# A change to a kernel

A Trainium2 kernel in raw Bass. Each change is traced through the code before it is run; then its result is given, and at the end why.

## The inputs

The reference program's inputs, by name, type and shape:

~~~text
x: float32 [4, 512, 128]
ctx_1024: float32 [4, 154, 128]
g_xattn: float32 [2]
g_ffn: float32 [2]
L0_xattn_Wq: float32 [128, 128]
L0_xattn_bq: float32 [128]
L0_xattn_Wk: float32 [128, 128]
L0_xattn_bk: float32 [128]
L0_xattn_Wv: float32 [128, 128]
L0_xattn_bv: float32 [128]
L0_xattn_Wo: float32 [128, 128]
L0_xattn_bo: float32 [128]
L0_ffn_w_gate: float32 [384, 128]
L0_ffn_w_up: float32 [384, 128]
L0_ffn_w_down: float32 [128, 384]
L1_xattn_Wq: float32 [128, 128]
L1_xattn_bq: float32 [128]
L1_xattn_Wk: float32 [128, 128]
L1_xattn_bk: float32 [128]
L1_xattn_Wv: float32 [128, 128]
L1_xattn_bv: float32 [128]
L1_xattn_Wo: float32 [128, 128]
L1_xattn_bo: float32 [128]
L1_ffn_wf: float32 [128, 128]
L1_ffn_uf: float32 [128, 128]
L1_ffn_bf: float32 [128]
L1_ffn_wi: float32 [128, 128]
L1_ffn_ui: float32 [128, 128]
L1_ffn_bi: float32 [128]
L1_ffn_wc: float32 [128, 128]
L1_ffn_uc: float32 [128, 128]
L1_ffn_bc: float32 [128]
L1_ffn_wo: float32 [128, 128]
L1_ffn_uo: float32 [128, 128]
L1_ffn_bo: float32 [128]
L1_ffn_in_c: float32 [128]
~~~

## The kernel

This version passes the check below. Parts that the changes do not touch are left out, as marked.

~~~python
from contextlib import ExitStack
import numpy as np
import concourse.bass as bass
from concourse import mybir
F32 = mybir.dt.float32
F32R = mybir.dt.float32r
I16 = mybir.dt.int16
U16 = mybir.dt.uint16
ALU = mybir.AluOpType
ACT = mybir.ActivationFunctionType
AX = mybir.AxisListType
P = 128
B, T, C = 4, 512, 128
TT = T // P
S = 154
H, D = 16, 8
G, J = 4, 4
NF = 3
TAIL0 = S - 32
OWN = P - TAIL0
SCALE = float(D) ** -0.5
EPS = 1e-5
NEG = -2.0 ** 126
QMAX = 32767.0
WMAX = 7.0
SMIN = 1e-12
NBLK = 36
PARTS = 4
SLOTS = 20
TILES = H + G
ROUNDS = 6
EARLY, LAST = 3, 13
PRING = 8
SRING = 2
MRING = 3
FRING = SRING + MRING + 2
WQ, WV, WO = 0, 1, 2
WL1 = 3
WF, UF, WI, UI, WC, UC, WOUT, UOUT = range(6, 14)
NW = 14
BQ, BF, BI, BC, INC, BK = 0, 2, 3, 4, 5, 6
NCOL = BK + 2 * G
RV, RO, RFO, RG = 0, 2, 4, 5
def max_units(layer):
    units = []
    for qt in range(TT):
        heads, keys = (J, P) if layer == 1 and qt == 0 else (J // 2, S)
        units += [(qt, h, heads, keys) for h in range(0, H, heads)]
    return units
UNITS = [max_units(0), max_units(1)]
def units_at(layer, i, slot):
    n = len(UNITS[layer])
    share = lambda k: range(n * k // (EARLY + LAST), n * (k + 1) // (EARLY + LAST))
    taken = []
    if slot < LAST and 0 <= i + 1 < B:
        first = 0 if (i, slot) == (-1, 0) else slot + EARLY
        taken += [(i + 1, u) for k in range(first, slot + EARLY + 1) for u in share(k)]
    if slot >= SLOTS - EARLY and i + 2 < B:
        taken += [(i + 2, u) for u in share(slot - SLOTS + EARLY)]
    return taken
def units_before(n):
    return sum(len(UNITS[m // B]) for m in range(n))
PE_PLAN = [(1, "tail0", -1), (3, "tail1", -1), (4, "pre", 2), (6, "q", 2), (7, "round0", 0), (8, "wo", -1),
# ... lines 64 to 68 left out
ACT_PLAN = [(5, "pre", 2), (6, "q", 2), (14, "top", 1), (16, "post", -1),
            (5, "step0", "first"), (7, "step1", "first"), (9, "step2", "first"),
            (17, "step0", "second"), (18, "step1", "second"), (19, "step2", "second")]
DVE_PLAN = [(0, "stat pre", 2), (3, "pre", 2), (3, "div0", -1), (3, "div1", -1), (5, "div2", -1), (6, "div3", -1),
            (7, "q", 2), (8, "wo", -1), (9, "stat post", -1), (13, "top", 1), (14, "post", -1), (16, "amax", -1),
            (10, "step", "first"), (19, "step", "second")]
STEPS = {(3, "first"): 0, (3, "second"): 1, (4, "first"): 2, (4, "second"): 3}
MISC_USERS = ("wo", "pre", "q", "post", "top")
WEIGHTS_AT = (0, B, 3)
def ahead(layer):
    return 1 + layer
def planned(plan, layer, i, slot):
    for at, what, shift in plan:
        if at != slot:
            continue
        if what.startswith(("step", "state")):
            if layer == 1 and (i, shift) in STEPS:
                yield what, STEPS[i, shift]
        elif i + shift in range(ahead(layer) if shift == 2 else 0, B) and (layer == 0 or what != "amax"):
            yield what, i + shift
def norm_order():
    order = []
    for layer in range(2):
        for i in range(-2, B + 1):
            order += [(kind, layer, b) for kind, b in (("pre", i + 2), ("post", i - 1)) if 0 <= b < B]
    return order
NORMS = norm_order()
# ... lines 96 to 98 left out
    for layer in range(2):
# ... lines 100 to 109 left out
def program(nc, x, w, wkr, ctxT, tailT, wffn, cols, rows, consts, masks, out):
    with ExitStack() as ctx:
        def sb(name, shape, dt=F32):
            return ctx.enter_context(nc.sbuf_tensor("sb_" + name, shape, dt))
        def bank(name):
            return ctx.enter_context(nc.psum_tensor("ps_" + name, [P, 512], F32))
        def sem(name):
            return ctx.enter_context(nc.semaphore(name))
# ... lines 118 to 120 left out
        tail_sb = sb("tail", [P, B, P])
# ... lines 122 to 125 left out
        cols_sb = sb("cols", [P, NCOL])
        lcols = sb("lcols", [P, 2 * G])
        hcols = sb("hcols", [P, NCOL])
        rows_sb = sb("rows", [P, 6, C])
        tg = sb("tg", [P, 4])
        bog = sb("bog", [P, 2, C])
        bvt = sb("bvt", [P, 2, C])
        consts_sb = sb("consts", [P, P + 3])
        ident = consts_sb[:, 0:P]
        own = consts_sb[:, P:P + 1]
        lowrow = consts_sb[:, P + 1:P + 2]
        keyrow = consts_sb[:, P + 2:P + 3]
        cmask = sb("cmask", [P, 2 * P + 32])
        identr = sb("identr", [P, P], F32R)
        maskr = sb("maskr", [P, 2 * P + 32], F32R)
        maskM, maskT, maskE = maskr[:, 0:P], maskr[:, P:2 * P], maskr[:, 2 * P:2 * P + 32]
        ones = sb("ones", [P, P])
        onesr = sb("onesr", [1, P], F32R)
# ... lines 144 to 151 left out
        K4 = sb("K4", [P, G, B, S], F32R)
        KT = sb("KT", [P, B, G, P], F32R)
        V4 = sb("V4", [P, B, G, J, 32])
        VT = sb("VT", [P, B, G, 64])
# ... lines 156 to 165 left out
        sc = sb("sc", [P, 5, 4])
        cst = sb("cst", [P, T])
        with ExitStack() as stretch:
            def sb_here(name, shape, dt=F32):
                return stretch.enter_context(nc.sbuf_tensor("sb_" + name, shape, dt))
            Q4 = [sb_here(f"Q4{n}", [P, G, T], F32R) for n in range(3)]
            Kd = [sb_here(f"Kd{n}", [P, G, J, S], F32R) for n in range(2)]
            qh = sb_here("qh", [P, 2, T], F32R)
            pr = sb_here("pr", [P, PRING, T])
            oq = sb_here("oq", [P, 2, T // 32, 2, 16])
            oc = sb_here("oc", [P, T // 32, 2, 2, D])
            oT = sb_here("oT", [P, T])
            gt = sb_here("gt", [P, 3, T])
# ... lines 179 to 184 left out
        with ExitStack() as stretch:
            def sb_here(name, shape, dt=F32):
                return stretch.enter_context(nc.sbuf_tensor("sb_" + name, shape, dt))
            s16 = sb_here("s16", [P, B, NF, T], U16)
            u16 = sb_here("u16", [P, B, NF, T], I16)
            uf = sb_here("uf", [P, B, NF, T])
            gf = sb_here("gf", [P, B, NF, T])
            g16 = sb_here("g16", [P, B, NF, T], I16)
            n16 = sb_here("n16", [P, B, T], I16)
            xq = sb_here("xq", [P, B, T])
        score = [bank(f"score{n}") for n in range(SRING)]
        top = [bank(f"top{n}") for n in range(MRING)]
        pv = [bank(f"pv{n}") for n in range(2)]
        misc = bank("misc")
        fbank = score + top + pv
        ybank = score + pv
# ... lines 201 to 204 left out
        const_r = sem("const_r")
        gates = sem("gates")
        lcol_r = sem("lcol_r")
        bias_r = sem("bias_r")
        ones_r, half_r = sem("ones_r"), sem("half_r")
        bfo_r = sem("bfo_r")
        q4_clear, kd_clear = sem("q4_clear"), sem("kd_clear")
        zero_r = sem("zero_r")
        misc_full = sem("misc_full")
        kmm, vmm = sem("kmm"), sem("vmm")
        kf_r, kh_r, k4_r = sem("kf_r"), sem("kh_r"), sem("k4_r")
        kd_r = sem("kd_r")
        kt_r = sem("kt_r")
# ... lines 218 to 221 left out
        q_in = [sem(f"q_in{n}") for n in range(3)]
        m_in = [sem(f"m_in{n}") for n in range(3)]
        top_r, top_red = sem("top_r"), sem("top_red")
        nmh_r, nms_r, nmT_r = sem("nmh_r"), sem("nms_r"), sem("nmT_r")
        score_r, exp_r, pv_r = sem("score_r"), sem("exp_r"), sem("pv_r")
# ... lines 227 to 244 left out
        def misc_read(name):
            kind = name[0]
            if kind in ("pre", "post"):
                return xnT_r, norm_no[name] + 1
            if kind == "q":
                return ql_r, B * name[1] + name[2] + 1
            if kind == "top":
                return nmT_r, B * name[1] + name[2] + 1
            if kind == "wo":
                return res_r, B * name[1] + name[2] + 1
            if kind == "w":
                return wT_r, name[1] + 1
            return (gtop_r if kind == "gt" else smax_r), name[1] + 1
        block = ctx.enter_context(nc.Block())
        def fill_misc(pe, name):
            if use[name] > 0:
                pe.wait_ge(*misc_read(misc_uses[use[name] - 1]))
        def weight(n):
            return wsb[:, n, :]
        @block.sync
        def _(sp):
            xd = x.rearrange("b (t p) c -> p b t c", p=P)
            sp.dma_start(xr[:, 0:TT, :], xd[:, 0]).then_inc(x_in[0], 16)
            sp.dma_start(wsb[:, 0:WL1, :], w[:, 0:WL1, :]).then_inc(w_in, 16)
            sp.dma_start(ctx_sb[:, :, :], ctxT).then_inc(k_in, 16)
            sp.dma_start(wkr_sb[:, 0, :, :], wkr[:, 0]).then_inc(k_in, 16)
            sp.dma_start(tail_sb[:, :, :], tailT).then_inc(tail_in, 16)
            for b in range(1, B):
                sp.dma_start(xr[:, TT * b:TT * b + TT, :], xd[:, b]).then_inc(x_in[b], 16)
            sp.dma_start(wf_sb[:, :, :], wffn).then_inc(wf_in, 16)
            sp.dma_start(wsb[:, WL1:NW, :], w[:, WL1:NW, :]).then_inc(wl_in, 16)
            sp.dma_start(wkr_sb[:, 1, :, :], wkr[:, 1]).then_inc(wl_in, 16)
            sp.dma_start(cmask[:, :], masks).then_inc(mask_in, 16)
            def queries(layer, b):
                n = B * layer + b
                sp.wait_ge(q4_clear, 3 * layer + min(b, 2) + 1)
                if n >= 3:
                    sp.wait_ge(score_r, TILES * (n - 2))
                for a, (src, ready) in enumerate(((qh, qh_r), (ql, ql_r), (qh, qh_r))):
                    sp.wait_ge(ready, n + 1)
                    sp.dma_start(Q4[n % 3][a:P:PARTS, :, :].bitcast(F32),
                                 src[:, n % 2, :].bitcast(F32)).then_inc(q_in[n % 3], 16)
            def tops(layer, b):
                n = B * layer + b
                sp.wait_ge(nmT_r, n + 1)
                for a in range(2):
                    sp.dma_start(Q4[n % 3][3 + PARTS * a:P:32, :, :].bitcast(F32),
                                 nmT[16 * a:16 * a + 16, n % 2, :].bitcast(F32)).then_inc(m_in[n % 3], 16)
            for layer in range(2):
                for b in range(ahead(layer)):
                    queries(layer, b)
                for i in range(-1, B + 1):
                    if ahead(layer) <= i + 2 < B:
                        queries(layer, i + 2)
                    if 0 <= i + 1 < B:
                        tops(layer, i + 1)
            od = out.rearrange("b (t p) c -> p b t c", p=P)
            for b in range(B):
                sp.wait_ge(out_r, b + 1)
                sp.dma_start(od[:, b], xr[:, TT * b:TT * b + TT, :]).then_inc(out_in, 16)
            sp.wait_ge(out_in, 16 * B)
        @block.gpsimd
        def _(pool):
            chained = [0]
            chain = ctx.enter_context(nc.semaphore("pool_chain"))
            def link(ins):
                chained[0] += 1
                ins.then_inc(chain, 1)
                pool.wait_ge(chain, chained[0])
            pool.memset(half[:, :], -0.5).then_inc(half_r, 1)
            def clear(layer):
                if layer == 1:
                    pool.wait_ge(o_r, B)
                    for b in range(3):
                        pool.memset(Q4[(B + b) % 3][:, :, :].bitcast(F32), 0.0).then_inc(q4_clear, 1)
                    pool.wait_ge(n3_r, B)
                for n in range(2):
                    pool.memset(Kd[n][:, :, :, :].bitcast(F32), 0.0).then_inc(kd_clear, 1)
            def keys_late():
                for g in range(G):
                    for part in range(2):
                        k = 2 * (G + g) + part
                        pool.wait_ge(kf_r, k - 2 * G + 1)
                        pool.wait_ge(kh_r, k + 1)
                        if k == 2 * G:
                            pool.wait_ge(score_r, TILES * B)
                        dst = K4[:, g, 2 * part:2 * part + 2, :].rearrange("p b s -> p (b s)")
                        pool.tensor_tensor(dst, kf[:, k % 2, :], kh[:, k % 2, :].bitcast(F32), ALU.subtract)\
                            .then_inc(k4_r, 1)
            def diagonal(layer, b):
                n = B * layer + b
                pool.wait_ge(top_r, units_before(n - 1))
                for j in range(J):
                    q = slice(32 * j, 32 * j + 32)
                    ins = pool.tensor_scalar(Kd[n % 2][q, :, j, :], K4[q, :, b, :].bitcast(F32), keyrow[q, 0:1], 1.0,
                                             ALU.mult, ALU.mult)
                    if j < J - 1:
                        link(ins)
                ins.then_inc(kd_r, 1)
                pool.wait_ge(kd_r, n + 1)
            def tail_keys(layer):
                pool.wait_ge(k4_r, 8 * layer + 8)
                for j in range(J):
                    q = slice(32 * j, 32 * j + 32)
                    ins = pool.tensor_copy(KT[q, :, :, 32 * j:32 * j + 32],
                                           K4[q, :, :, TAIL0:S].rearrange("p g b s -> p b g s"))
                    if j < J - 1:
                        link(ins)
                ins.then_inc(kt_r, 1)
                pool.wait_ge(kt_r, layer + 1)
# ... lines 355 to 393 left out
            def biased(layer, b):
                n = B * layer + b
                if n >= 2:
                    pool.wait_ge(res_r, n - 1)
                if layer == 1:
                    pool.wait_ge(x2_r, b + 1)
                else:
                    pool.wait_ge(x_in[b], 16)
                pool.wait_ge(bias_r, 4)
                for t in range(TT):
                    ins = pool.tensor_tensor(xg[:, n % 2, t, :], xr[:, TT * b + t, :], bog[:, layer, :], ALU.add)
                ins.then_inc(xg_r, 1)
            def root(k):
                pool.wait_ge(mv_r, k + 1)
                pool.tensor_scalar(var[:, k % 4, :], mv[:, k % 4, :, 1], EPS, 1.0, ALU.add, ALU.mult).then_inc(var_r, 1)
                pool.wait_ge(var_r, k + 1)
                pool.tensor_tensor(rstd[:, k % 4, :], var[:, k % 4, :], half[:, :], ALU.pow).then_inc(rstd_r, 1)
            pool.wait_ge(half_r, 1)
            clear(0)
            for layer in range(2):
                root(norm_no["pre", layer, 0])
                root(norm_no["pre", layer, 1])
                if layer == 0:
                    for n in (1, 2):
                        pool.memset(Q4[n][:, :, :].bitcast(F32), 0.0).then_inc(q4_clear, 1)
                    frames()
                    values(0)
# ... lines 421 to 435 left out
        def _(act):
            act.dma_start(consts_sb[:, :], consts).then_inc(small_in, 16)
            act.dma_start(cols_sb[:, :], cols).then_inc(small_in, 16)
            act.dma_start(rows_sb[:, :, :], rows.partition_broadcast(P)).then_inc(small_in, 16)
            act.wait_ge(small_in, 48)
            act.activation(tg[:, :], rows_sb[:, RG, 0:4], ACT.Tanh).then_inc(gates, 1)
            act.activation(hcols[:, :], cols_sb[:, :], ACT.Copy, scale=0.5)
            def copy_k(layer):
                for g in range(G):
                    for part in range(2):
# ... lines 446 to 453 left out
                        act.activation(kh[:, k % 2, :], kbank[k % len(kbank)][:, 0:2 * S], ACT.Identity, bias=lcols[:, col:col + 1],
                                       scale=lowrow).then_inc(kh_r, 1)
            def copy_v(layer):
                for t in range(2):
                    act.wait_ge(vmm, 2 * layer + t + 1)
                    act.activation(vf[:, t, :], pv[t][:, :], ACT.Copy).then_inc(vf_r, 1)
            def diagonal(layer, b):
                n = B * layer + b
                act.wait_ge(k4_r, 8 * layer + 8)
                act.wait_ge(kd_clear, 2 * layer + n % 2 + 1)
                for j in range(J):
                    q = slice(32 * j, 32 * j + 32)
                    ins = act.activation(Kd[n % 2][q, :, j, :], K4[q, :, b, :].bitcast(F32), ACT.Copy, scale=keyrow[q, 0:1])
                ins.then_inc(kd_r, 1)
            def copy_normed(kind, layer, b):
                act.wait_ge(misc_full, use[kind, layer, b] + 1)
                if kind == "pre":
                    if (layer, b) != (0, 0):
                        act.wait_ge(qh_r, B * layer + b)
                    dst = xnT[:, :]
                else:
                    dst = pnT[:, b, :]
                    if layer == 1:
                        act.wait_ge(n16_r, B)
                act.activation(dst, misc[:, :], ACT.Copy).then_inc(xnT_r, 1)
            def copy_q(layer, b):
                n = B * layer + b
                act.wait_ge(misc_full, use["q", layer, b] + 1)
                if n >= 2:
                    act.wait_ge(q_in[(n - 2) % 3], 3 * 16 * ((n - 2) // 3 + 1))
                act.activation(qh[:, n % 2, :], misc[:, :], ACT.Identity,
                               bias=cols_sb[:, BQ + layer:BQ + layer + 1]).then_inc(qh_r, 1)
            def copy_top(layer, b):
                n = B * layer + b
                act.wait_ge(misc_full, use["top", layer, b] + 1)
                if n >= 2:
                    act.wait_ge(m_in[(n - 2) % 3], 2 * 16 * ((n - 2) // 3 + 1))
                act.activation(nmT[:, n % 2, :], misc[0:32, :], ACT.Copy).then_inc(nmT_r, 1)
            def exps(layer, b, t):
                k = TILES * (B * layer + b) + t
                act.wait_ge(score_r, k + 1)
                if k >= PRING:
                    m, old = divmod(k - PRING, TILES)
                    act.wait_ge(pv_r, ROUNDS * m + (old // 4 + 1 if old < H else ROUNDS))
                q0 = P if layer == 1 and t >= H else 0
                act.activation(pr[:, k % PRING, q0:T], score[k % SRING][:, q0:T], ACT.Exp, scale=SCALE).then_inc(exp_r, 1)
            def gate_of(b, k):
                act.wait_ge(gmm, 3 * b + k + 1)
                if b > 0:
                    act.wait_ge(c_r, b + 2)
                bias = (hcols[:, BF:BF + 1], hcols[:, BI:BI + 1], cols_sb[:, BC:BC + 1])[k]
                act.activation(gt[:, k, :], top[k][:, :], ACT.Tanh, bias=bias, scale=(0.5, 0.5, 1.0)[k]).then_inc(gt_r, 1)
            copy_normed("pre", 0, 0)
            copy_q(0, 0)
            act.wait_ge(lcol_r, 1)
            copy_k(0)
            for layer in range(2):
# ... lines 511 to 516 left out
                if layer == 0:
                    diagonal(0, 0)
                    copy_v(0)
                    diagonal(0, 1)
                    act.activation(identr[:, :], ident[:, :], ACT.Copy).then_inc(const_r, 1)
                    act.wait_ge(mask_in, 16)
                    act.activation(maskr[:, :], cmask[:, :], ACT.Copy).then_inc(const_r, 1)
                for i in range(-1, B + 1):
                    for slot in range(SLOTS):
# ... lines 526 to 536 left out
                        if (layer, i, slot) == WEIGHTS_AT:
                            for k in range(3):
                                n = min(4, 9 - 4 * k)
                                act.wait_ge(misc_full, use["w", k] + 1)
                                act.activation(wfT[:, 4 * k:4 * k + n, :], misc[:, 0:n * P], ACT.Copy).then_inc(wT_r, 1)
                if layer == 0:
                    def up16(c):
                        act.wait_ge(sc_r, 2)
                        act.activation(u16[:, c, :, :], uf[:, c, :, :], ACT.Copy, scale=sc[:, 1, 2:3]).then_inc(u16_r, 1)
                    for t in range(24):
                        act.wait_ge(fmm, t + 1)
                        dst = uf if t < 12 else gf
                        act.activation(dst[:, t % 12 // 3, t % 3, :], fbank[t % FRING][:, :], ACT.Copy).then_inc(fev, 1)
                        if t in (19, 21):
                            up16((t - 19) // 2)
                    up16(2)
                    up16(3)
                    for c in range(B):
                        act.wait_ge(g16_r, c + 1)
                        act.wait_ge(sc_r, 3)
                        act.activation(gf[:, c, :, :], g16[:, c, :, :], ACT.Tanh, scale=sc[:, 2, 3:4]).then_inc(th_r, 1)
                        if c > 0:
                            act.wait_ge(th_r, c + 1)
# ... lines 560 to 563 left out
                    for c in range(1, B):
                        act.wait_ge(sc_r, 4)
                        act.activation(g16[:, c, :, :], gf[:, c, :, :], ACT.Copy, scale=sc[:, 3, 3:4]).then_inc(n2a_r, 1)
                    for c in range(1, B):
                        act.wait_ge(n3_r, c + 1)
                        act.activation(gf[:, c, :, :], g16[:, c, :, :], ACT.Copy, scale=sc[:, 4, 1:2]).then_inc(xo_r, 1)
            for b in range(B):
                act.wait_ge(ymm, b + 1)
                act.activation(yt[:, b, :, :], ybank[b][:, :], ACT.Tanh).then_inc(y_r, 1)
        @block.tensor
        def _(pe):
            def keys(layer):
                if layer == 1:
                    pe.wait_ge(wl_in, 32)
                for g in range(G):
                    for part in range(2):
                        k = 2 * (G * layer + g) + part
                        if k >= len(kbank):
                            pe.wait_ge(k4_r if layer == 0 else kh_r, k - len(kbank) + 1)
                        pe.matmul(kbank[k % len(kbank)][:, 0:2 * S], wkr_sb[:, layer, g, :],
                                  ctx_sb[:, 2 * part:2 * part + 2, :], start=True, stop=True).then_inc(kmm, 1)
            def values(layer):
                pe.wait_ge(tail_in, 16)
                pe.wait_ge(*((w_in, 16) if layer == 0 else (wl_in, 32)))
                for t in range(2):
                    for b in range(B):
                        keys = (ctx_sb[:, b, 0:P], tail_sb[:, b, :])[t]
                        ins = pe.matmul(pv[t][:, P * b:P * b + P], keys, weight(WL1 * layer + WV), start=True, stop=True)
                    ins.then_inc(vmm, 1)
            def turn_normed(kind, layer, b):
                k = norm_no[kind, layer, b]
                pe.wait_ge(xn_r, k + 1)
                fill_misc(pe, (kind, layer, b))
                for t in range(TT):
                    ins = pe.transpose(misc[:, P * t:P * t + P], xn[:, kind == "post", t, :], ident[:, :])
                ins.then_inc(misc_full, 1)
            def project_q(layer, b):
                pe.wait_ge(xnT_r, norm_no["pre", layer, b] + 1)
                fill_misc(pe, ("q", layer, b))
                pe.matmul(misc[:, :], weight(WL1 * layer + WQ), xnT[:, :], start=True, stop=True).then_inc(misc_full, 1)
            def scores_for_top(layer, b, u):
                n = B * layer + b
                k = units_before(n) + u
                if u == 0:
                    pe.wait_ge(q_in[n % 3], 3 * 16 * (n // 3 + 1))
                    pe.wait_ge(kd_r, n + 1)
                if k >= MRING:
                    pe.wait_ge(top_red, k - MRING + 1)
                qt, h0, heads, keys = UNITS[layer][u]
                masked = layer == 1 and qt < 2
                ps = top[k % MRING]
                g, j = h0 // J, h0 % J
                cols = ps[:, 0:keys * heads].rearrange("p (h k) -> p h k", h=heads)
                ins = pe.matmul(cols, Q4[n % 3][:, g, P * qt:P * qt + P], Kd[n % 2][:, g, j:j + heads, 0:keys],
                                start=True, stop=not masked, skip_group_check=True)
                if masked:
                    lo = 0 if qt == 0 else P
                    ins = pe.matmul(cols[:, :, lo:keys], identr[:, :],
                                    maskM[:, 0:keys - lo].unsqueeze(1).to_broadcast([P, heads, keys - lo]),
                                    start=False, stop=True, skip_group_check=True)
                ins.then_inc(top_r, 1)
            def turn_top(layer, b):
                n = B * layer + b
                pe.wait_ge(nms_r, n + 1)
                fill_misc(pe, ("top", layer, b))
                for t in range(TT):
                    ins = pe.transpose(misc[0:32, P * t:P * t + P],
                                       nms[:, t, :, :, :].rearrange("p a j g -> p (a j g)").bitcast(F32), ident[:, :])
                ins.then_inc(misc_full, 1)
            def scores(layer, b, t):
# ... lines 634 to 636 left out
                    pe.wait_ge(m_in[n % 3], 2 * 16 * (n // 3 + 1))
                if k >= SRING:
                    pe.wait_ge(exp_r, k - SRING + 1)
                ps = score[k % SRING]
                if t < H:
                    g, j = t % G, t // G
                    ins = pe.matmul(ps[:, :], K4[32 * j:32 * j + 32, g, b, 0:P],
                                    Q4[n % 3][32 * j:32 * j + 32, g, :], start=True, stop=(layer == 0),
                                    skip_group_check=True)
                    if layer == 1:
                        ins = pe.matmul(ps[:, 0:P], identr[:, :], maskT, start=False, stop=True, skip_group_check=True)
                else:
                    if t == H and b == 0:
                        pe.wait_ge(kt_r, layer + 1)
                    q0 = P if layer == 1 else 0
                    ins = pe.matmul(ps[:, q0:T], KT[:, b, t - H, :], Q4[n % 3][:, t - H, q0:T],
                                    start=True, stop=(layer == 0), skip_group_check=True)
                    if layer == 1:
                        ins = pe.matmul(ps[:, P:P + 32], identr[:, :], maskE, start=False, stop=True,
                                        skip_group_check=True)
                ins.then_inc(score_r, 1)
            def weigh(layer, b, r):
                n = B * layer + b
                if r == 0 and b == 0:
                    pe.wait_ge(v_r, layer + 1)
                if r in (0, 2) and n > 0:
                    pe.wait_ge(pvx, 2 * (n - 1) + r // 2 + 1)
                pe.wait_ge(exp_r, TILES * n + (4 * r + 4 if r < 4 else TILES))
                acc = pv[r // 2 if r < 4 else r - 4]
                q0 = P if layer == 1 and r >= 4 else 0
# ... lines 667 to 674 left out
            def project_out(layer, b):
                n = B * layer + b
                pe.wait_ge(oT_r, n + 1)
                fill_misc(pe, ("wo", layer, b))
                for t in range(TT):
                    ins = pe.matmul(misc[:, P * t:P * t + P], oT[:, P * t:P * t + P], weight(WL1 * layer + WO),
                                    start=True, stop=True)
                ins.then_inc(misc_full, 1)
            def state(b, k):
                if k == 0:
                    pe.wait_ge(c_r, b + 2)
                    pe.wait_ge(top_red, units_before(2 * B))
                if b > 0:
                    pe.wait_ge(gt_r, 3 * b - 2 + k)
                pe.matmul(top[k][:, :], weight((UF, UI, UC)[k]), cst[:, :], start=True, stop=False, skip_group_check=True)
            def step(b, k):
                if k == 0:
                    pe.wait_ge(xnT_r, norm_no["post", 1, b] + 1)
                pe.matmul(top[k][:, :], weight((WF, WI, WC)[k]), pnT[:, b, :], start=False, stop=True,
                          skip_group_check=True).then_inc(gmm, 1)
            def outputs_x(b):
                if b == 0:
                    pe.wait_ge(bfo_r, 3)
                    pe.wait_ge(exp_r, 2 * TILES * B)
                if b == 2:
                    pe.wait_ge(pvx, 2 * 2 * B)
                for a in range(2):
                    pe.matmul(ybank[b][:, :], onesr[:, :], bfo[:, a:a + 1, :].to_broadcast([1, TT, C]),
                              start=(a == 0), stop=False, skip_group_check=True)
                for t in range(TT):
                    pe.matmul(ybank[b][:, P * t:P * t + P], pnT[:, b, P * t:P * t + P], weight(WOUT),
                              start=False, stop=False, skip_group_check=True)
            def turn_weights():
                pe.wait_ge(wq_r, 1)
                for k in range(3):
                    fill_misc(pe, ("w", k))
                    for m in range(4 * k, min(4 * k + 4, 9)):
                        blk = wf_sb[:, 4 * m:4 * m + 4, :].rearrange("p a c -> p (a c)")
                        ins = pe.transpose(misc[:, P * (m % 4):P * (m % 4) + P], blk, ident[:, :])
                    ins.then_inc(misc_full, 1)
            def global_top(k):
                pe.wait_ge(amx_r, k + 1)
                fill_misc(pe, ("gt", k))
                pe.transpose(misc[0:1, 0:P], amx[:, k:k + 1], ident[:, :]).then_inc(misc_full, 1)
                pe.wait_ge(gtop_r, k + 1)
                fill_misc(pe, ("gb", k))
                pe.matmul(misc[:, 0:1], ones[0:1, :], gtop[0:1, k:k + 1], start=True, stop=True).then_inc(misc_full, 1)
# ... lines 722 to 804 left out
        def _(dve):
            chained = [0]
            chain = ctx.enter_context(nc.semaphore("chain"))
            def link(ins):
                chained[0] += 1
                ins.then_inc(chain, 1)
                dve.wait_ge(chain, chained[0])
            def keys():
                for g in range(G):
                    for part in range(2):
                        k = 2 * g + part
                        dve.wait_ge(kh_r, k + 1)
                        dst = K4[:, g, 2 * part:2 * part + 2, :].rearrange("p b s -> p (b s)")
                        dve.scalar_tensor_tensor(out=dst, in0=kbank[k % len(kbank)][:, 0:2 * S],
                                                 scalar=cols_sb[:, BK + g:BK + g + 1],
                                                 in1=kh[:, k % 2, :].bitcast(F32), op0=ALU.add,
                                                 op1=ALU.subtract).then_inc(k4_r, 1)
            def weights():
                dve.wait_ge(wf_in, 16)
                link(dve.tensor_reduce(wabs[:, 0, :], wf_sb[:, :, :], AX.X, ALU.max, apply_absolute_value=True))
                link(dve.tensor_scalar(wabs[:, 1, :], wabs[:, 0, :], 1.0 / WMAX, SMIN, ALU.mult, ALU.max))
                link(dve.reciprocal(wabs[:, 2, :], wabs[:, 1, :]))
                wide = [P, NBLK, 32]
                link(dve.tensor_tensor(wn16[:, :, :], wf_sb[:, :, :],
                                       wabs[:, 2, :].unsqueeze(2).to_broadcast(wide), ALU.mult))
                link(dve.tensor_scalar(wn16[:, :, :], wn16[:, :, :], WMAX, -WMAX - 1.0, ALU.min, ALU.max))
                dve.tensor_tensor(wf_sb[:, :, :], wn16[:, :, :],
                                  wabs[:, 1, :].unsqueeze(2).to_broadcast(wide), ALU.mult).then_inc(wq_r, 1)
            def norm_stats(kind, layer, b):
                k = norm_no[kind, layer, b]
# ... lines 835 to 846 left out
            def norm(kind, layer, b):
                k = norm_no[kind, layer, b]
                dve.wait_ge(mv_r, k + 1)
                dve.wait_ge(rstd_r, k + 1)
                if B * layer + b > 0:
                    dve.wait_ge(xnT_r, norm_no[kind, (B * layer + b - 1) // B, (b - 1) % B] + 1)
                for t in range(TT):
                    ins = dve.tensor_scalar(xn[:, kind == "post", t, :], xr[:, TT * b + t, :], mv[:, k % 4, t, 0:1],
                                            rstd[:, k % 4, t:t + 1], ALU.subtract, ALU.mult)
                ins.then_inc(xn_r, 1)
            def normed_max(b):
                dve.wait_ge(xn_r, norm_no["post", 0, b] + 1)
                dve.tensor_reduce(amax[:, 0, b:b + 1], xn[:, 1, :, :], AX.XY, ALU.max,
                                  apply_absolute_value=True).then_inc(am_r, 1)
            def q_low(layer, b):
                n = B * layer + b
                dve.wait_ge(qh_r, n + 1)
                if n >= 2:
                    dve.wait_ge(q_in[(n - 2) % 3], 3 * 16 * ((n - 2) // 3 + 1))
                dve.scalar_tensor_tensor(out=ql[:, n % 2, :], in0=misc[:, :],
                                         scalar=cols_sb[:, BQ + layer:BQ + layer + 1],
                                         in1=qh[:, n % 2, :].bitcast(F32), op0=ALU.add,
                                         op1=ALU.subtract).then_inc(ql_r, 1)
            def take_top(layer, b, u):
                k = units_before(B * layer + b) + u
                qt, h0, heads, keys = UNITS[layer][u]
                dve.wait_ge(top_r, k + 1)
                dve.tensor_reduce(nm[:, qt, h0:h0 + heads],
                                  top[k % MRING][:, 0:keys * heads].rearrange("p (h k) -> p h k", h=heads),
                                  AX.X, ALU.max, negate=True).then_inc(top_red, 1)
            def split_top(layer, b):
                n = B * layer + b
                dve.wait_ge(top_red, units_before(n + 1))
                src = nm[:, :, :].rearrange("p t (g j) -> p t j g", g=G)
                part = [nms[:, :, a, :, :] for a in range(2)]
                if n > 0:
                    dve.wait_ge(nmT_r, n)
                dve.tensor_copy(part[0], src).then_inc(nmh_r, 1)
                dve.wait_ge(nmh_r, n + 1)
                dve.tensor_tensor(part[1], src, part[0].bitcast(F32), ALU.subtract).then_inc(nms_r, 1)
# ... lines 887 to 904 left out
            def residual(layer, b):
                n = B * layer + b
                dve.wait_ge(misc_full, use["wo", layer, b] + 1)
                dve.wait_ge(xg_r, n + 1)
                dve.scalar_tensor_tensor(out=xr[:, TT * b:TT * b + TT, :].rearrange("p t c -> p (t c)"),
                                         in0=misc[:, :], scalar=tg[:, layer:layer + 1],
                                         in1=xg[:, n % 2, :, :].rearrange("p t c -> p (t c)"),
                                         op0=ALU.mult, op1=ALU.add).then_inc(res_r, 1)
            def update(b):
                if b == 0:
                    dve.wait_ge(v_r, 2)
                dve.wait_ge(gt_r, 3 * b + 1)
                dve.scalar_tensor_tensor(out=tmp[:, 0, :], in0=gt[:, 0, :], scalar=1.0, in1=cst[:, :],
                                         op0=ALU.add, op1=ALU.mult).then_inc(ct_r, 1)
                dve.wait_ge(gt_r, 3 * b + 3)
                dve.scalar_tensor_tensor(out=tmp[:, 1, :], in0=gt[:, 1, :], scalar=1.0, in1=gt[:, 2, :],
                                         op0=ALU.add, op1=ALU.mult).then_inc(ct_r, 1)
                dve.wait_ge(ct_r, 2 * b + 2)
                dve.scalar_tensor_tensor(out=cst[:, :], in0=tmp[:, 0, :], scalar=0.5, in1=tmp[:, 1, :],
                                         op0=ALU.mult, op1=ALU.add).then_inc(c_r, 1)
            def part_max(k, n_parts):
                dve.wait_ge(am_r, am_count[k])
                dve.tensor_reduce(amx[:, k:k + 1], amax[:, k, 0:n_parts], AX.X, ALU.max).then_inc(amx_r, 1)
            def full_max(k):
                dve.wait_ge(misc_full, use["gt", k] + 1)
                dve.tensor_reduce(gtop[0:1, k:k + 1], misc[0:1, 0:P], AX.X, ALU.max).then_inc(gtop_r, 1)
            def factors(src, to, constant, aps):
                while True:
                    first, second = constant, aps[0] if aps else None
                    constant, aps = (aps[1] if len(aps) > 1 else None), aps[2:]
                    ins = dve.tensor_scalar(to, src, first, second, ALU.mult, *((ALU.mult,) if second is not None else ()))
                    if constant is None:
                        return ins
                    link(ins)
                    src = to
            def scale_of(k, raw=1.0, aps=()):
                dve.wait_ge(gtop_r, k + 1)
                dve.wait_ge(misc_full, use["gb", k] + 1)
                factors(misc[:, 0:1], sc[:, k, 0:1], raw, aps).then_inc(smax_r, 1)
                dve.wait_ge(smax_r, k + 1)
                link(dve.tensor_scalar(sc[:, k, 1:2], sc[:, k, 0:1], 1.0 / QMAX, SMIN, ALU.mult, ALU.max))
                link(dve.reciprocal(sc[:, k, 2:3], sc[:, k, 1:2]))
                src, constant = (sc[:, k, 1:2], 0.5) if k == 2 else (sc[:, k, 2:3], raw)
                factors(src, sc[:, k, 3:4], constant, aps).then_inc(sc_r, 1)
                dve.wait_ge(sc_r, k + 1)
            def ffn():
                flat = lambda t, c: t[:, c, :, :].rearrange("p m t -> p (m t)")
                def whole_max(k, c, src):
                    dve.tensor_reduce(amax[:, k, c:c + 1], flat(src, c), AX.X, ALU.max,
                                      apply_absolute_value=True).then_inc(am_r, 1)
                def absmax(k, t, src):
                    dve.wait_ge(fev, t + 1)
                    dve.tensor_reduce(amax[:, k, t % 12:t % 12 + 1], src[:, t % 12 // 3, t % 3, :], AX.X, ALU.max,
                                      apply_absolute_value=True).then_inc(am_r, 1)
# ... lines 959 to 1033 left out
            for n in range(2):
                dve.tensor_scalar(bvt[:, n, :], rows_sb[:, RV + n, :], own[:, 0:1], None, ALU.mult).then_inc(bias_r, 1)
            dve.tensor_copy(onesr[:, :], ones[0:1, :]).then_inc(bfo_r, 1)
            dve.tensor_copy(bfo[:, 0, :], rows_sb[0:1, RFO, :]).then_inc(bfo_r, 1)
# ... lines 1038 to 1042 left out
            for layer in range(2):
                for i in range(-1, B + 1):
# ... lines 1045 to 1067 left out
                    if layer == 0 and i == B - 1:
                        dve.tensor_scalar(cst[:, :].rearrange("p (t c) -> p t c", c=P),
                                          ones[:, :].unsqueeze(1).to_broadcast([P, TT, P]),
                                          cols_sb[:, INC:INC + 1], 2.0, ALU.mult, ALU.mult).then_inc(c_r, 1)
                        dve.wait_ge(wl_in, 32)
                        for wu in (UF, UI, UC, UOUT):
# ... lines 1074 to 1077 left out
            for b in range(B):
# ... lines 1079 to 1081 left out
                dve.scalar_tensor_tensor(out=xb, in0=yb, scalar=tg[:, 3:4], in1=xb,
                                         op0=ALU.mult, op1=ALU.add).then_inc(out_r, 1)
_WEIGHTS = ["L0_xattn_Wq", "L0_xattn_Wv", "L0_xattn_Wo", "L1_xattn_Wq", "L1_xattn_Wv", "L1_xattn_Wo",
            "L1_ffn_wf", "L1_ffn_uf", "L1_ffn_wi", "L1_ffn_ui", "L1_ffn_wc", "L1_ffn_uc", "L1_ffn_wo",
            "L1_ffn_uo"]
def constants():
    a = np.arange(P)
    ident = np.eye(P)
    top = np.where(a[None, :] > a[:, None], NEG, 0.0)
    main = np.where(a[:, None] > a[None, :], NEG, 0.0)
    tail = np.where((a % 32)[:, None] > np.arange(32)[None, :] + OWN, NEG, 0.0)
    own = (a % 32 >= OWN)[:, None]
    low = (a % PARTS == 2)[:, None]
    key = (a % PARTS < 3)[:, None]
    return tuple(np.concatenate(parts, axis=1).astype(np.float32) for parts in ((ident, own, low, key), (top, main, tail)))
def kernel(**inputs):
    import concourse.bacc as bacc
    from concourse.bass_utils import run_bass_kernel_spmd
    order = np.arange(C).reshape(G, J, D).transpose(1, 2, 0).reshape(-1)
    turned = []
    for name in _WEIGHTS:
        t = np.asarray(inputs[name]).T
        turned.append(t[:, order] if name.endswith("Wq") else t)
    wkr = np.zeros((C, 2, G, J, 32), np.float32)
    bkr = np.ones((J, 32, 2, G), np.float32)
    for n in range(2):
        wk = np.asarray(inputs[f"L{n}_xattn_Wk"]).T.reshape(C, G, J, D)
        bk = np.asarray(inputs[f"L{n}_xattn_bk"]).reshape(G, J, D)
        for part in range(3):
            wkr[:, n, :, :, part::PARTS] = wk
            bkr[:, part::PARTS, n, :] = bk.transpose(1, 2, 0)
    ctx = np.asarray(inputs["ctx_1024"]).transpose(2, 0, 1)
    tail = np.zeros((C, B, 4, 32), np.float32)
    tail[:, :, :, OWN:] = ctx[:, :, None, P:]
    wffn = [np.asarray(inputs[f"L0_ffn_w_{n}"]).reshape(NF, P, C).transpose(1, 0, 2).reshape(P, -1) for n in ("gate", "up")]
    wffn.append(np.asarray(inputs["L0_ffn_w_down"]))
    cols = [np.asarray(inputs[f"{n}"])[order] for n in ("L0_xattn_bq", "L1_xattn_bq")]
    cols += [np.asarray(inputs[f"L1_ffn_{n}"]) for n in ("bf", "bi", "bc", "in_c")]
    gates = np.zeros(C, np.float32)
    gates[0:2], gates[2:4] = inputs["g_xattn"], inputs["g_ffn"]
    rows = [np.asarray(inputs[n]) for n in ("L0_xattn_bv", "L1_xattn_bv", "L0_xattn_bo", "L1_xattn_bo", "L1_ffn_bo")]
    arrays = {
        "x": np.asarray(inputs["x"]),
        "w": np.stack(turned, axis=1),
        "wkr": wkr.reshape(C, 2, G, P),
        "ctxT": ctx,
        "tailT": tail.reshape(C, B, P),
        "wffn": np.concatenate(wffn, axis=1).reshape(P, NBLK, 32),
        "cols": np.concatenate([np.stack(cols, axis=1), bkr.reshape(P, 2 * G)], axis=1),
        "rows": np.stack(rows + [gates], axis=0),
        "consts": constants()[0],
        "masks": constants()[1],
    }
    arrays = {k: np.ascontiguousarray(v) for k, v in arrays.items()}
    nc = bacc.Bacc("TRN2", target_bir_lowering=False, num_devices=1)
    args = [nc.dram_tensor(k, v.shape, F32, kind="ExternalInput").ap() for k, v in arrays.items()]
    out = nc.dram_tensor("out", (B, T, C), F32, kind="ExternalOutput").ap()
    program(nc, *args, out)
    result = run_bass_kernel_spmd(nc, [arrays], core_ids=[0])
    return result.results[0]["out"]
~~~

## The check

Each version is built for the chip and then run in the instruction-level simulator with its race detector on. The run must end, and the outputs must be finite and agree with the reference within bounds. A version can fail by a data race, a semaphore race, a deadlock, NaN or inf, wrong values, a read of memory that it has not written, or a refusal by the build. The simulator fills memory that was never written with NaN and refuses most reads of bytes that still belong to an earlier tile.

## Change 1, to the kernel above

~~~diff
--- before.py
+++ after.py
@@ -130,11 +130,10 @@
         tg = sb("tg", [P, 4])
         bog = sb("bog", [P, 2, C])
         bvt = sb("bvt", [P, 2, C])
-        consts_sb = sb("consts", [P, P + 3])
+        consts_sb = sb("consts", [P, P + 2])
         ident = consts_sb[:, 0:P]
         own = consts_sb[:, P:P + 1]
         lowrow = consts_sb[:, P + 1:P + 2]
-        keyrow = consts_sb[:, P + 2:P + 3]
         cmask = sb("cmask", [P, 2 * P + 32])
         identr = sb("identr", [P, P], F32R)
         maskr = sb("maskr", [P, 2 * P + 32], F32R)
@@ -169,7 +168,8 @@
             def sb_here(name, shape, dt=F32):
                 return stretch.enter_context(nc.sbuf_tensor("sb_" + name, shape, dt))
             Q4 = [sb_here(f"Q4{n}", [P, G, T], F32R) for n in range(3)]
-            Kd = [sb_here(f"Kd{n}", [P, G, J, S], F32R) for n in range(2)]
+            Kd = [sb_here(f"Kd{n}", [P, G, J, S], F32R) for n in range(3)]
+            nil = sb_here("nil", [32, T])
             qh = sb_here("qh", [P, 2, T], F32R)
             pr = sb_here("pr", [P, PRING, T])
             oq = sb_here("oq", [P, 2, T // 32, 2, 16])
@@ -188,10 +188,10 @@
             s16 = sb_here("s16", [P, B, NF, T], U16)
             u16 = sb_here("u16", [P, B, NF, T], I16)
             uf = sb_here("uf", [P, B, NF, T])
+            n16 = sb_here("n16", [P, B, T], I16)
+            xq = sb_here("xq", [P, B, T])
             gf = sb_here("gf", [P, B, NF, T])
             g16 = sb_here("g16", [P, B, NF, T], I16)
-            n16 = sb_here("n16", [P, B, T], I16)
-            xq = sb_here("xq", [P, B, T])
         score = [bank(f"score{n}") for n in range(SRING)]
         top = [bank(f"top{n}") for n in range(MRING)]
         pv = [bank(f"pv{n}") for n in range(2)]
@@ -208,7 +208,7 @@
         bias_r = sem("bias_r")
         ones_r, half_r = sem("ones_r"), sem("half_r")
         bfo_r = sem("bfo_r")
-        q4_clear, kd_clear = sem("q4_clear"), sem("kd_clear")
+        q4_clear, kd_clear, nil_r = sem("q4_clear"), sem("kd_clear"), sem("nil_r")
         zero_r = sem("zero_r")
         misc_full = sem("misc_full")
         kmm, vmm = sem("kmm"), sem("vmm")
@@ -261,6 +261,8 @@
                 pe.wait_ge(*misc_read(misc_uses[use[name] - 1]))
         def weight(n):
             return wsb[:, n, :]
+        def q_landed(n):
+            return q_in[n % 3], 16 * (3 + 5 * (n // 3))
         @block.sync
         def _(sp):
             xd = x.rearrange("b (t p) c -> p b t c", p=P)
@@ -280,10 +282,15 @@
                 sp.wait_ge(q4_clear, 3 * layer + min(b, 2) + 1)
                 if n >= 3:
                     sp.wait_ge(score_r, TILES * (n - 2))
+                    sp.wait_ge(nil_r, layer + 1)
                 for a, (src, ready) in enumerate(((qh, qh_r), (ql, ql_r), (qh, qh_r))):
                     sp.wait_ge(ready, n + 1)
                     sp.dma_start(Q4[n % 3][a:P:PARTS, :, :].bitcast(F32),
                                  src[:, n % 2, :].bitcast(F32)).then_inc(q_in[n % 3], 16)
+                if n >= 3:
+                    for a in range(2):
+                        sp.dma_start(Q4[n % 3][3 + PARTS * a:P:32, :, :].bitcast(F32),
+                                     nil[16 * a:16 * a + 16, :]).then_inc(q_in[n % 3], 16)
             def tops(layer, b):
                 n = B * layer + b
                 sp.wait_ge(nmT_r, n + 1)
@@ -318,8 +325,10 @@
                     for b in range(3):
                         pool.memset(Q4[(B + b) % 3][:, :, :].bitcast(F32), 0.0).then_inc(q4_clear, 1)
                     pool.wait_ge(n3_r, B)
-                for n in range(2):
-                    pool.memset(Kd[n][:, :, :, :].bitcast(F32), 0.0).then_inc(kd_clear, 1)
+                for n in range(3):
+                    pool.memset(Kd[(B * layer + n) % 3][:, :, :, :].bitcast(F32), 0.0).then_inc(kd_clear, 1)
+                    if n == 1:
+                        pool.memset(nil[:, :], 0.0).then_inc(nil_r, 1)
             def keys_late():
                 for g in range(G):
                     for part in range(2):
@@ -333,11 +342,12 @@
                             .then_inc(k4_r, 1)
             def diagonal(layer, b):
                 n = B * layer + b
-                pool.wait_ge(top_r, units_before(n - 1))
+                if n >= 3:
+                    pool.wait_ge(score_r, TILES * (n - 2))
+                pool.wait_ge(kd_clear, 3 * layer + min(b, 2) + 1)
                 for j in range(J):
                     q = slice(32 * j, 32 * j + 32)
-                    ins = pool.tensor_scalar(Kd[n % 2][q, :, j, :], K4[q, :, b, :].bitcast(F32), keyrow[q, 0:1], 1.0,
-                                             ALU.mult, ALU.mult)
+                    ins = pool.tensor_copy(Kd[n % 3][q, :, j, :], K4[q, :, b, :])
                     if j < J - 1:
                         link(ins)
                 ins.then_inc(kd_r, 1)
@@ -460,10 +470,10 @@
             def diagonal(layer, b):
                 n = B * layer + b
                 act.wait_ge(k4_r, 8 * layer + 8)
-                act.wait_ge(kd_clear, 2 * layer + n % 2 + 1)
+                act.wait_ge(kd_clear, 3 * layer + b + 1)
                 for j in range(J):
                     q = slice(32 * j, 32 * j + 32)
-                    ins = act.activation(Kd[n % 2][q, :, j, :], K4[q, :, b, :].bitcast(F32), ACT.Copy, scale=keyrow[q, 0:1])
+                    ins = act.activation(Kd[n % 3][q, :, j, :], K4[q, :, b, :].bitcast(F32), ACT.Copy)
                 ins.then_inc(kd_r, 1)
             def copy_normed(kind, layer, b):
                 act.wait_ge(misc_full, use[kind, layer, b] + 1)
@@ -480,7 +490,7 @@
                 n = B * layer + b
                 act.wait_ge(misc_full, use["q", layer, b] + 1)
                 if n >= 2:
-                    act.wait_ge(q_in[(n - 2) % 3], 3 * 16 * ((n - 2) // 3 + 1))
+                    act.wait_ge(*q_landed(n - 2))
                 act.activation(qh[:, n % 2, :], misc[:, :], ACT.Identity,
                                bias=cols_sb[:, BQ + layer:BQ + layer + 1]).then_inc(qh_r, 1)
             def copy_top(layer, b):
@@ -605,7 +615,7 @@
                 n = B * layer + b
                 k = units_before(n) + u
                 if u == 0:
-                    pe.wait_ge(q_in[n % 3], 3 * 16 * (n // 3 + 1))
+                    pe.wait_ge(*q_landed(n))
                     pe.wait_ge(kd_r, n + 1)
                 if k >= MRING:
                     pe.wait_ge(top_red, k - MRING + 1)
@@ -614,7 +624,7 @@
                 ps = top[k % MRING]
                 g, j = h0 // J, h0 % J
                 cols = ps[:, 0:keys * heads].rearrange("p (h k) -> p h k", h=heads)
-                ins = pe.matmul(cols, Q4[n % 3][:, g, P * qt:P * qt + P], Kd[n % 2][:, g, j:j + heads, 0:keys],
+                ins = pe.matmul(cols, Q4[n % 3][:, g, P * qt:P * qt + P], Kd[n % 3][:, g, j:j + heads, 0:keys],
                                 start=True, stop=not masked, skip_group_check=True)
                 if masked:
                     lo = 0 if qt == 0 else P
@@ -640,9 +650,8 @@
                 ps = score[k % SRING]
                 if t < H:
                     g, j = t % G, t // G
-                    ins = pe.matmul(ps[:, :], K4[32 * j:32 * j + 32, g, b, 0:P],
-                                    Q4[n % 3][32 * j:32 * j + 32, g, :], start=True, stop=(layer == 0),
-                                    skip_group_check=True)
+                    ins = pe.matmul(ps[:, :], Kd[n % 3][:, g, j, 0:P], Q4[n % 3][:, g, :], start=True,
+                                    stop=(layer == 0), skip_group_check=True)
                     if layer == 1:
                         ins = pe.matmul(ps[:, 0:P], identr[:, :], maskT, start=False, stop=True, skip_group_check=True)
                 else:
@@ -862,7 +871,7 @@
                 n = B * layer + b
                 dve.wait_ge(qh_r, n + 1)
                 if n >= 2:
-                    dve.wait_ge(q_in[(n - 2) % 3], 3 * 16 * ((n - 2) // 3 + 1))
+                    dve.wait_ge(*q_landed(n - 2))
                 dve.scalar_tensor_tensor(out=ql[:, n % 2, :], in0=misc[:, :],
                                          scalar=cols_sb[:, BQ + layer:BQ + layer + 1],
                                          in1=qh[:, n % 2, :].bitcast(F32), op0=ALU.add,
@@ -1092,8 +1101,7 @@
     tail = np.where((a % 32)[:, None] > np.arange(32)[None, :] + OWN, NEG, 0.0)
     own = (a % 32 >= OWN)[:, None]
     low = (a % PARTS == 2)[:, None]
-    key = (a % PARTS < 3)[:, None]
-    return tuple(np.concatenate(parts, axis=1).astype(np.float32) for parts in ((ident, own, low, key), (top, main, tail)))
+    return tuple(np.concatenate(parts, axis=1).astype(np.float32) for parts in ((ident, own, low), (top, main, tail)))
 def kernel(**inputs):
     import concourse.bacc as bacc
     from concourse.bass_utils import run_bass_kernel_spmd
~~~

### Trace

1. Hunks in order.
- `consts` loses a column and `keyrow` goes; the host array loses it too.
- `Kd` becomes a ring of 3; `nil` [32,T] is new.
- `n16` and `xq` move ahead of `gf`.
- `nil_r` is new; `q_landed(n)` gives 16*(3+5*(n//3)).
- `queries` adds two nil DMAs for n>=3.
- `clear` zeroes three Kd and nil.
- Pool `diagonal` swaps its `top_r` wait for `score_r` and `kd_clear`, and copies unmasked.
- Act `diagonal` copies unmasked and waits 3*layer+b+1.
- `copy_q`, `q_low` and PE use `q_landed`.
- `scores_for_top` and `scores` read `Kd[n % 3]`.

2. Constants. `consts_sb` is P+2 = 130 wide; host parts ident, own, low give 128+1+1 = 130. The printed uses of `keyrow` are both replaced. This agrees.

3. Does an unmasked Kd spoil the maxima? Partitions with p%4 == 3 of K4 hold 1 (`bkr` is ones there, `wkr` zero). They add Q4 rows 3 mod 4 to the top scores, so those rows must be zero then. `tops` fills only rows 3 and 7 of each 32. For n=0,1,2 `q4_clear` memsets precede. For n=3, Q4[0] holds the values of batch 0; the nil DMAs write `3 + PARTS * a:P:32`, the same rows. For n=4,5,6 the layer 1 memsets clear slots 1,2,0; n=7 reuses slot 1 and nil clears it. Rows 11, 15 and so on stay zero. Shapes: 4 partitions x 4 x 512 against 16 x 512, both 8192 elements. The maxima keep their values.

4. Semaphore counts. q_in[0] takes n=0 (48), n=3 (+80=128), n=6 (+80=208); `q_landed` gives 48, 128, 208. q_in[1]: n=1 48, n=4 128, n=7 208. q_in[2]: n=2 48, n=5 128. Each value is the total of all DMAs so far, so partial completion cannot meet it, in line with the Trainium skill's DMA page on the full count. Could n=3 increments arrive before DVE waits for 48 in `q_low(0,2)`? `queries(0,3)` needs `qh_r` 4, whose bank fill follows earlier misc readers, `ql_r` among them. Ordered.

5. Nil DMAs against neighbours. They follow `score_r` >= 20*(n-2), so the readers of batch n-3 are finished. `tops(n)` needs `nmT_r` n+1, which follows `scores_for_top(n)`, and that waits `q_landed(n)`, nil included. Queue order is not relied on.

6. Who writes nil? Pool memset in `clear(0)`, `nil_r` 1, before n=3. In layer 1 `clear(1)` rewrites it after `n3_r` B and `queries` waits for 2, so n=4..7 read fresh zeros. SP could stall there: `n3_r` comes from the FFN quantisation, which layer 1 input needs anyway. No cycle is shown.

7. Kd ring. Layer 0 clears slots 0,1,2; layer 1 clears (4+n)%3 = 1,2,0, matching n=4,5,6. Act waits 1,2 in layer 0 and 4,5 for b=0,1 in layer 1. Pool waits 3 for b=2 and b=3, and 6 for b=2,3 in layer 1. Reuse n=3 on slot 0: the last reader is now `scores(0,0)`, finished at `score_r` 20 = TILES*(3-2). n=7 waits 100, the end of n=4. Only block (j,j) is rewritten, so off-diagonal zeros survive.

8. Score matmul. `Kd[n % 3][:, g, j, 0:P]` is [128,128] and `Q4[:, g, :]` is [128,512], one bank. Rows outside block j are zero and Q4 there is finite, so the product equals the old 32-row one, row-maximum rows included. PE waited `kd_r` n+1 in `scores_for_top` at u == 0, earlier in its order.

9. Aliasing, bytes from the stretch base. Attention: Q4 0..24576, Kd0 ..34432, Kd1 ..44288, Kd2 ..54144, nil ..56192, qh ..60288, pr ..76672, oq ..80768, oc ..82816, oT ..84864, gt ..91008. FFN: s16 ..12288, u16 ..24576, uf ..49152, n16 ..53248, xq ..61440, gf ..86016, g16 ..98304. Does the Kd2 or nil memset destroy live gf? Both end at 56192, below 61440, over uf, n16 and xq. Act evacuates all 24 `fmm` results before the tanh work that precedes the last `n3_r`, so xq looks spent; parts of `ffn` are left out. pr over gf is written only after a layer 1 `score_r`, behind PE's earlier FFN reads.

10. Does layer 0 keep Kd2 until n16 is written? Quantising needs the post norms of all four batches, later than `scores(0,3)`. That closes it.

11. Removed wait: `pool.wait_ge(top_r, units_before(n - 1))`. For n=2 it meant batch 0 tops were finished, hence K4 complete and act's first `kd_r` increment made. Now n=2 waits only `kd_clear` 3. Can pool read K4 early? `tail_keys` waits `k4_r` 8, but its call place is left out. Can pool increment `kd_r` before act's n=1, so that PE's wait for 2 is met wrongly? `values(0)` is partly left out. A preceding `root("pre",0,2)` would close it: `mv_r` for that norm comes from DVE slot 0 of i=0, behind `take_top` of batch 1 units taken at i=-1 slots 17..19, and those needed act's second diagonal. The pool loop is left out, so this stays open. Batch 2 tops start at i=0 slot 17, which makes a call after that root plausible.

12. Deadlock by the stronger wait: n=3 needs scores of batch 0, issued at i=0, while tops of batch 3 begin at i=1 slot 17. A call in iteration 1 is safe; the call place is unseen.

13. Space. The attention stretch grows 9856+2048 bytes to 91008 visible; the FFN stretch was already 98304. Unseen buffers follow, so the total cannot be formed. The overlap absorbs much of the growth.

14. Operands. Pool `tensor_copy` from F32R to F32R is SBUF to SBUF, legal for GpSimd with no PSUM involved. `memset` goes through a F32 view.

15. Weighing: the printed lines close values, counts, ring reuse and aliasing. The riskiest new access is pool's n=2 diagonal, with its `kd_r` increment and no `top_r` wait; K4 is covered by `pool.wait_ge(k4_r, 8 * layer + 8)` if `tail_keys` comes first. A semaphore race there and a refusal for space are the remaining risks. The forecast is a pass.

Verdict before the run: it passes the check (chance of passing: 66 in 100).

### Result

The version passed the check. It also gave the right result on a Trainium2 chip.

## Why change 1 passed

A near version failed with a data race:

~~~text
RaceCondition: Single-core race (core 0)
WRITE(sb_Kd2) without proper synchronization with prior op READ(sb_gf) which is PE instruction #448, but this WRITE is only synchronized with PE instructions through #447.
Prior Instruction I-2128 :  PE Matmult wait:S[kh_r]>=16 out=[dt.float32@ps_score0_set:[[512, 128], [1, 128]]] in=[dt.float32@sb_wfT_set+768:[[1152, 128], [1, 128]], dt.float32@sb_gf_set:[[6144, 128], [1, 128]]] start_tensor_calc=True stop_tensor_calc=False tile_size=(128, 128) tile_position=(0, 0) 
Current Instruction I-448 :  PL Memset out=[dt.float32@sb_Kd2_set:[[2464, 128], [1, 2464]]] mode=Const constant=0  update:S[kd_clear]++1
~~~

From that version to this one:

~~~diff
--- before.py
+++ after.py
@@ -189,8 +189,8 @@
             u16 = sb_here("u16", [P, B, NF, T], I16)
             uf = sb_here("uf", [P, B, NF, T])
+            n16 = sb_here("n16", [P, B, T], I16)
+            xq = sb_here("xq", [P, B, T])
             gf = sb_here("gf", [P, B, NF, T])
             g16 = sb_here("g16", [P, B, NF, T], I16)
-            n16 = sb_here("n16", [P, B, T], I16)
-            xq = sb_here("xq", [P, B, T])
         score = [bank(f"score{n}") for n in range(SRING)]
         top = [bank(f"top{n}") for n in range(MRING)]
~~~

The easiest place to break was `clear(1)`. After `pool.wait_ge(n3_r, B)` it zeroes `Kd[(B * layer + n) % 3]`, and the attention and FFN stretches share addresses. From the stretch base, in bytes per partition, Kd2 covers 44288 to 54144 and nil 54144 to 56192.

In the near version gf came straight after uf, at 49152, so Kd2 overlapped its first 4992 bytes. The message names that pair: Pool Memset I-448 on `sb_Kd2` (2464 elements, 9856 bytes) against PE Matmult I-2128, which reads `sb_gf` at offset 0 after `S[kh_r]>=16`. The clear was ordered only through PE #447, so the waits before it do not cover PE #448.

Here n16 and xq stand between uf and gf. n16 ends at 53248, xq at 61440, and gf starts there. Kd2 and nil now lie over the tail of uf, n16 and the head of xq. The printed ACT code copies all 24 `fmm` results out before its tanh work; that the last uses of uf, n16 and xq precede `n3_r` B rests on left-out `ffn` lines, and the race-free run agrees. The first buffer to reach gf is pr, and its layer 1 writes follow `score_r`, raised by PE matmuls after those reads. The rule comes from code and message: bytes under a clear need a wait covering their last reader.

The trace in hindsight. The forecast was right. Step 9 decided it: its byte map puts Kd2, ending at 54144, and nil, ending at 56192, below gf at 61440, so the overlap of the near version is gone. It never said why that matters, that `n3_r` leaves a later PE read of gf uncovered. One detail is loose: step 9 says that both end at 56192, while its own map ends Kd2 at 54144; nothing rests on it. Step 15 ranked Pool's n=2 `diagonal` as riskiest, though the near version broke at the clear over gf. Steps 11 and 12 rested on the left-out Pool loop, step 9 on parts of `ffn`, and step 13 on unseen buffers. The pass settles the fit in space, and in the simulator the `kd_r` order and the absence of a deadlock; the chip result was correct.

To carry over. When a buffer is added to one of two scopes that share addresses, recompute both byte maps and check that the wait before each early clear covers the last reader, on every engine, of whatever the grown buffer now overlaps.
